# A change to a kernel

A Trainium2 kernel in raw Bass. Each change is traced through the code before it is run; then its result is given, and at the end why.

## The inputs

The reference program's inputs, by name, type and shape:

~~~text
L0_attn_x: float32 [16, 512, 256]
L0_attn_w_q: float32 [256, 256]
L0_attn_w_k: float32 [16, 256]
L0_attn_w_v: float32 [16, 256]
L0_attn_w_out: float32 [256, 256]
L0_attn_softmax_scale: float32 [1]
L0_ffn_W1: float32 [1024, 256]
L0_ffn_b1: float32 [1024]
L0_ffn_W2: float32 [256, 1024]
L0_ffn_b2: float32 [256]
L1_attn_A_log: float32 [128]
L1_attn_B_w: float32 [128, 256]
L1_attn_B_b: float32 [128]
L1_attn_C_w: float32 [256, 128]
L1_attn_C_b: float32 [256]
L1_attn_norm_g: float32 [256]
L1_attn_norm_b: float32 [256]
L1_attn_ff1_w: float32 [128, 384]
L1_attn_ff1_b: float32 [128]
L1_attn_ff2_w: float32 [128, 384]
L1_attn_ff2_b: float32 [128]
L1_attn_ta_w: float32 [128, 384]
L1_attn_ta_b: float32 [128]
L1_attn_tb_w: float32 [128, 384]
L1_attn_tb_b: float32 [128]
L1_attn_out_w: float32 [256, 128]
L1_attn_out_b: float32 [256]
L1_ffn_weight: float32 [256, 256]
L1_ffn_bias: float32 [256]
~~~

## The kernel

This version passes the check below. Parts that the changes do not touch are left out, as marked.

~~~python
from contextlib import ExitStack
import numpy as np
import concourse.bass as bass
from concourse import mybir
ALU = mybir.AluOpType
ACT = mybir.ActivationFunctionType
AX_X = mybir.AxisListType.X
F32 = mybir.dt.float32
BF16 = mybir.dt.bfloat16
FP8 = mybir.dt.float8e4
P = 128
BLOCK_POS = 32
GROUP = P // BLOCK_POS
TICKS = 16
STEPS = 8
LN_EPS = 1e-5
FP6_MAX = 7.5
QBLOCK = 32
LEAD_Q = 2
LEAD_ATTN = 0
LEAD_FFN = -1
LEAD_SSM = -2
LEAD_REC = -6
LEAD_OUT = -7
LEAD_LAST = -8
BANK_USES = (
    (LEAD_LAST, LEAD_FFN, LEAD_FFN, LEAD_FFN, LEAD_FFN, LEAD_FFN, 1, LEAD_OUT),
    (LEAD_Q, LEAD_Q, LEAD_SSM, LEAD_SSM, LEAD_OUT, LEAD_SSM, LEAD_FFN, LEAD_FFN),
)
G0_LAST, G0_OT, G0_ATT, G0_PROJ, G0_X1T, G0_FFN1, G0_NM, G0_XDT = range(8)
G1_XT, G1_Q, G1_XNT, G1_B, G1_OUT, G1_XPART, G1_FFN1, G1_FFN2 = range(8)
def block_net(nc, x, w_q, w_k, w_v, w_out, softmax_scale, W1, b1, W2, b2, A_log, B_w, B_b, C_w, C_b,
              norm_g, norm_b, ff1_w, ff1_b, ff2_w, ff2_b, ta_w, ta_b, tb_w, tb_b, out_w, out_b,
              ffn_w, ffn_bias, q_dram, m_dram, x2_dram, out):
    B, S, D = x.shape
    DK = w_k.shape[0]
    H = D // DK
    F = W1.shape[0]
    N = A_log.shape[0]
    NB = S // BLOCK_POS
    R = B // GROUP
    TILES = NB * R
    KT = D // P
    TT = S // P
    FT = F // P
    HG = H // 4
    SPLIT = 6 * DK
    AUG = SPLIT + 2
    GW = 3 * B
    assert (KT, TT, R, H, DK, N, STEPS * R) == (2, 4, 4, 16, 16, P, BLOCK_POS)
    FIRST, LAST = -LEAD_Q, TILES - 1 - LEAD_LAST
    MAIN0, MAIN1 = 2, NB - 1
    def live(m):
        return not isinstance(m, int) or 0 <= m < TILES
    def uses_before(bank, n):
        lo = n if isinstance(n, int) else MAIN0 * R
        count = sum(0 <= t + lead < TILES for t in range(FIRST, lo) for lead in BANK_USES[bank])
        return count if isinstance(n, int) else count + (n - lo) * len(BANK_USES[bank])
    def use(bank, n, which):
        return uses_before(bank, n) + sum(live(n + lead) for lead in BANK_USES[bank][:which])
    def wait(eng, sem, count):
        if not (isinstance(count, int) and count <= 0):
            eng.wait_ge(sem, count)
    def settle(eng):
        eng.sem_inc(settled[eng.engine], 1)
    with ExitStack() as ctx:
        def sb(name, shape, dt=F32):
            return ctx.enter_context(nc.sbuf_tensor(name, shape, dt))
        def sem(name):
            return ctx.enter_context(nc.semaphore(name))
        def bank(name):
            return ctx.enter_context(nc.psum_tensor(name, [P, 512], F32))
        max_bank = [bank("max_bank0"), bank("max_bank1")]
        score_bank = [bank("score_bank0"), bank("score_bank1")]
        value_bank = bank("value_bank")
        gate_bank = bank("gate_bank")
        gen_bank = [bank("gen_bank0"), bank("gen_bank1")]
        setup_bank = max_bank + score_bank
        ident = sb("ident", [P, P])
# ... lines 80 to 90 left out
        gcT = sb("gcT", [P, 3, P])
        ghT = sb("ghT", [P, 3, P])
        owT = sb("owT", [P, D])
        wdT = sb("wdT", [P, KT, D])
        NROW = FT + 1 + 4 + 3 * KT + 1
        rows = sb("rows", [NROW, P])
        cols = sb("cols", [P, NROW])
        C_B1, C_BB, C_G, C_CB, C_NB, C_NG, C_A = 0, FT, FT + 1, FT + 5, FT + 5 + KT, FT + 5 + 2 * KT, FT + 5 + 3 * KT
        scale_col = sb("scale_col", [P, 1])
        b2_row = sb("b2_row", [P, D])
        ob_row = sb("ob_row", [P, D])
        fb_row = sb("fb_row", [P, D])
        bias_b = sb("bias_b", [P, 1])
        bias_g = sb("bias_g", [P, 4])
        keep_hi = sb("keep_hi", [P, 2])
        from_row = sb("from_row", [P, 8])
        apow = sb("apow", [P, S])
        ainv = sb("ainv", [P, S])
        small = sb("small", [P, 32])
        kaug = sb("kaug", [AUG, B, S], BF16)
        vaug = sb("vaug", [P, B, TT, 32])
# ... lines 112 to 127 left out
        x1T = sb("x1T", [P, KT, P])
        hT = sb("hT", [P, FT, P])
        x2r = sb("x2r", [P, D])
        x2 = sb("x2", [P, D])
        x2s = sb("x2s", [P, D])
        xn = sb("xn", [P, D])
        xnT = sb("xnT", [P, KT, P])
        bs = sb("bs", [P, GROUP, BLOCK_POS])
        csum = sb("csum", [P, GROUP, BLOCK_POS])
        carry = sb("carry", [P, R, GROUP])
        states = sb("states", [P, P])
        xpart = sb("xpart", [P, 2, BLOCK_POS, 3, B])
        gates = sb("gates", [P, GW])
        diff = sb("diff", [P, B])
        mixed = sb("mixed", [P, B])
        hseq = sb("hseq", [P, 2, STEPS, B])
        x2f = sb("x2f", [P, D])
        x3r = sb("x3r", [P, D])
# ... lines 146 to 181 left out
        const_made = sem("const_made")
        setup_dve = sem("setup_dve")
        setup_act = sem("setup_act")
        turned = sem("turned")
        turned_out = sem("turned_out")
        product = sem("product")
        scale_sum = sem("scale_sum")
        keep_made = sem("keep_made")
        product_out = sem("product_out")
        xk_loaded = [sem("xk_loaded0"), sem("xk_loaded1")]
        xk_turned = sem("xk_turned")
        xk_copied = sem("xk_copied")
        k_made = sem("k_made")
        v_made = sem("v_made")
        v_kept = sem("v_kept")
        k_step = sem("k_step")
# ... lines 198 to 207 left out
        filled = [sem("filled0"), sem("filled1")]
        emptied = [sem("emptied0"), sem("emptied1")]
# ... lines 210 to 224 left out
        ssm_step = sem("ssm_step")
        rec_preact = sem("rec_preact")
        tanh_done = sem("tanh_done")
        mix_step = sem("mix_step")
        h_done = sem("h_done")
# ... lines 230 to 255 left out
        for f in range(FT):
            for k in range(KT):
                turns += [(raw_1[:, f, k * P:(k + 1) * P], P, P, w1T[:, k, f * P:(f + 1) * P], one, ("w1", 3))]
        for f in range(FT):
            for m in range(KT):
                turns += [(raw_2[:, m, f * P:(f + 1) * P], P, P, w2T[:, f, m * P:(m + 1) * P], one, ("w2", 4))]
        GATES_MIXED, F_QUANTISED, W1_TERNARY, W2_TERNARY, DVE_SETUP = 3, 11, 17, 23, 42
        KEEP_STEPS = 10
        block = ctx.enter_context(nc.Block())
        def run_times(eng, tile_time):
            def one_block(c, rs=range(R)):
                for r in rs:
                    tile_time(c, r, c * R + r)
            one_block(-1, range(R - LEAD_Q, R))
            for c in range(MAIN0):
                one_block(c)
            with eng.Fori(MAIN0, MAIN1) as c:
                one_block(c)
            for c in range(MAIN1, LAST // R + 1):
                one_block(c)
        @block.sync
        def _(sp):
            sp.dma_start(rows[0:FT, :], b1.rearrange("(r p) -> r p", p=P)).then_inc(loaded["rows"], 16)
            sp.dma_start(rows[C_BB:C_BB + 1, :], B_b.rearrange("(r p) -> r p", p=P)).then_inc(loaded["rows"], 16)
            for g, v in enumerate((ff1_b, ff2_b, ta_b, tb_b)):
# ... lines 281 to 301 left out
            def load_x(c, r, m):
                for g in range(GROUP):
                    sp.dma_start(xt[g * BLOCK_POS:(g + 1) * BLOCK_POS, r, :],
                                 x[r * GROUP + g, bass.ds(c * BLOCK_POS, BLOCK_POS), :]).then_inc(x_loaded, 16)
# ... lines 306 to 376 left out
        def _(pe):
# ... lines 378 to 381 left out
            def turn(j):
                src, rn, cn, _, _, (key, st) = turns[j]
                if key not in seen:
                    seen.add(key)
                    pe.wait_ge(loaded[key], need[key])
                    wait(pe, setup_dve, stage[st])
                wait(pe, turned_out, j - 3)
                pe.transpose(setup_bank[j % 4][0:cn, 0:rn], src, ident[0:rn, 0:rn]).then_inc(turned, 1)
# ... lines 390 to 425 left out
                        last = pe.matmul(score_bank[1][:, t * DK:(t + 1) * DK], xTk[:, k, t * P:(t + 1) * P], wvT[:, k, :],
                                         start=(k == 0), stop=(k == KT - 1))
                last.then_inc(v_made, 1)
            pe.wait_ge(v_kept, B)
            pe.wait_ge(k_step, 4 * B)
            pe.wait_ge(setup_dve, DVE_SETUP)
            def tile_time(c, r, n):
                for t in range(TICKS):
                    u, tt = divmod(t, 4)
                    z = TICKS * n + t
                    m = n + LEAD_REC
                    if live(m):
                        if t == 0:
                            cm, rm = (c - 1 if r >= 2 else c - 2), (r + 2) % R
                            pe.wait_ge(emptied[1], uses_before(1, n))
                            wait(pe, tanh_done, STEPS * m)
                            par = cm % 2
                            pe.matmul(gate_bank[:, 0:STEPS * GW], ident[:, :],
                                      xpart[:, bass.ds(par, 1), rm * STEPS:(rm + 1) * STEPS, :, :].rearrange("p a s g b -> p (a s g b)"),
                                      start=True, stop=False, skip_group_check=True)
                        if t % 2 == 0:
                            k = t // 2
                            wait(pe, h_done, STEPS * m + k)
                            prev = hseq[:, r % 2, k - 1, :] if k else hseq[:, (r + 1) % 2, STEPS - 1, :]
                            for g in range(3):
                                last = pe.matmul(gate_bank[:, k * GW + g * B:k * GW + (g + 1) * B], ghT[:, g, :], prev,
                                                 start=False, stop=True, skip_group_check=True)
                            last.then_inc(rec_preact, 1)
                    um = (u + 1) % 4
                    m = n + 1 if u < 3 else n + 2
                    if live(m):
                        slot, b = (r + m_lead(u)) % R, 4 * ((r + m_lead(u)) % R) + um
                        w = TICKS * m + 4 * um + tt
                        if um == 0 and tt == 0:
                            pe.wait_ge(q_ordered, m + 1)
                        wait(pe, max_taken, w - 1)
                        pe.matmul(max_bank[tt % 2][:, :], qaug[0:SPLIT, slot, um, 4 * tt:4 * tt + 4, :].rearrange("p h s -> p (h s)"),
                                  kaug[0:SPLIT, b, :], start=True, stop=True).then_inc(max_scores, 1)
                    if live(n):
                        if t == 0:
                            pe.wait_ge(nm_placed, 16 * (n + 1))
                        wait(pe, exp_done, z - 1)
                        pe.matmul(score_bank[t % 2][:, :], kaug[:, 4 * r + u, tt * P:(tt + 1) * P],
                                  qaug[:, r, u, :, :].rearrange("p h s -> p (h s)"), start=True, stop=True).then_inc(scores_ready, 1)
                    mv, rv, tv = (n, r, t - 2) if t >= 2 else (n - 1, (r - 1) % R, t + 14)
                    if live(mv):
                        uv, ttv = divmod(tv, 4)
                        if tv == 0:
                            wait(pe, values_out, mv)
                        pe.wait_ge(exp_done, TICKS * mv + tv + 1)
                        for g in range(4):
                            last = pe.matmul(value_bank[32 * g:32 * g + 32, :].rearrange("p (k t) -> p k t", k=HG)[:, :, uv * BLOCK_POS:(uv + 1) * BLOCK_POS],
                                             vaug[:, 4 * rv + uv, ttv, :],
                                             probs[:, tv % 4, :].rearrange("p (k g s) -> p k g s", k=HG, g=4)[:, :, g, :],
                                             start=(ttv == 0), stop=(ttv == TT - 1), tile_position=(0, 32 * g))
                        last.then_inc(pv_done, 1)
                    general(c, r, n, t)
            def m_lead(u):
                return 1 if u < 3 else 2
            def general(c, r, n, t):
                g0, g1 = gen_bank
                def take(bank, which):
                    wait(pe, emptied[bank], use(bank, n, which))
                def turn_tile(dst, src):
                    for k in range(KT):
                        last = pe.transpose(dst[:, k * P:(k + 1) * P], src[:, k * P:(k + 1) * P], ident[:, :])
                    return last
                if t == 0 and live(n + LEAD_Q):
                    m = n + LEAD_Q
                    take(1, G1_XT)
                    pe.wait_ge(x_loaded, 64 * (m + 1))
                    turn_tile(g1, xt[:, (r + 2) % R, :]).then_inc(filled[1], 1)
                if t == 1 and live(n + LEAD_LAST):
                    take(0, G0_LAST)
# ... lines 500 to 522 left out
                if t == 6 and live(n + LEAD_SSM):
                    take(1, G1_B)
                    for k in range(KT):
                        last = pe.matmul(g1[:, 0:P], bwgT[:, k, :], xnT[:, k, :], start=(k == 0), stop=(k == KT - 1))
                    last.then_inc(filled[1], 1)
                if t == 7 and live(n + LEAD_FFN):
                    take(0, G0_PROJ)
                    for k in range(KT):
                        last = pe.matmul(g0[:, 0:D], attT[:, k, :], woT[:, k, :], start=(k == 0), stop=(k == KT - 1))
                    last.then_inc(filled[0], 1)
                if t == 8 and live(n + LEAD_OUT):
                    take(1, G1_OUT)
                    pe.wait_ge(h_done, STEPS * (n + LEAD_OUT + 1))
                    pe.matmul(g1[:, 0:D], hseq[:, (r + 1) % 2, :, :], owT[:, :], start=True, stop=True).then_inc(filled[1], 1)
                if t == 9 and live(n + LEAD_FFN):
                    take(0, G0_X1T)
                    pe.wait_ge(ln_done[LN1], n + LEAD_FFN + 1)
                    turn_tile(g0, x1).then_inc(filled[0], 1)
                if t == 10 and live(n + LEAD_SSM):
                    take(1, G1_XPART)
                    pe.wait_ge(ssm_step, 6 * (n + LEAD_SSM + 1))
                    for g in range(3):
                        last = pe.matmul(g1[:, g * P:(g + 1) * P], gcT[:, g, :], states[:, :], start=True, stop=True)
                    last.then_inc(filled[1], 1)
                if t in (11, 13) and live(n + LEAD_FFN):
                    half = (t - 11) // 2
                    take(half, G0_FFN1 if half == 0 else G1_FFN1)
                    for f in range(4):
                        for k in range(KT):
                            last = pe.matmul(gen_bank[half][:, f * P:(f + 1) * P], w1T[:, k, (4 * half + f) * P:(4 * half + f + 1) * P],
                                             x1T[:, k, :], start=(k == 0), stop=(k == KT - 1))
                    last.then_inc(filled[half], 1)
                if t == 12 and live(n + 1):
                    take(0, G0_NM)
                    pe.wait_ge(max_taken, TICKS * (n + 2))
                    pe.transpose(g0[0:16, 0:P], nmax[:, (r + 1) % 2, :], ident[:, :]).then_inc(filled[0], 1)
                if t == 14 and live(n + LEAD_OUT):
                    take(0, G0_XDT)
                    pe.wait_ge(xd_ready, n + LEAD_OUT + 1)
                    turn_tile(g0, xd).then_inc(filled[0], 1)
                if t == 15 and live(n + LEAD_FFN):
                    take(1, G1_FFN2)
                    pe.wait_ge(emptied[0], use(0, n, G0_FFN1) + 1)
                    for f in range(FT):
                        last = pe.matmul(g1[:, 0:D], hT[:, f, :], w2T[:, f, :], start=(f == 0), stop=(f == FT - 1))
                    last.then_inc(filled[1], 1)
            run_times(pe, tile_time)
        @block.scalar
        def _(act):
            act.wait_ge(loaded["bcast"], 64)
            act.wait_ge(const_made, 6)
            for j, (_, rn, cn, dst, scale, _) in enumerate(turns):
                act.wait_ge(turned, j + 1)
                src = setup_bank[j % 4][0:cn, 0:rn]
                dsts = dst if isinstance(dst, list) else [dst]
                for d in dsts:
                    d, s = d if isinstance(d, tuple) else (d, scale)
                    last = act.activation(d, src, ACT.Copy, scale=s)
                last.then_inc(turned_out, 1)
                if j == 0:
                    act.wait_ge(turned_out, 1)
                    act.activation(small[:, 0:1], cols[:, C_A:C_A + 1], ACT.Exp, scale=-1.0).then_inc(setup_act, 1)
            act.wait_ge(product, 1)
            act.activation(gcT[:, :, :], value_bank[:, 0:3 * P].rearrange("p (g n) -> p g n", g=3), ACT.Copy).then_inc(product_out, 1)
            for b in range(B):
                act.wait_ge(xk_turned, b + 1)
                wait(act, v_made, b)
                for k in range(KT):
                    act.activation(xTk[:, k, :], gen_bank[k][:, :], ACT.Copy).then_inc(xk_copied, 1)
                act.wait_ge(k_made, b + 1)
                wait(act, k_step, 4 * b)
                act.activation(khi[0:SPLIT, :], score_bank[0][0:SPLIT, :], ACT.Copy).then_inc(k_step, 1)
                act.wait_ge(v_made, b + 1)
                act.activation(vaug[:, b, :, 0:DK], score_bank[1][:, 0:TT * DK].rearrange("p (t d) -> p t d", t=TT), ACT.Copy).then_inc(v_kept, 1)
            def tile_time(c, r, n):
                g0, g1 = gen_bank
                for t in range(TICKS):
                    z = TICKS * n + t
                    m = n + LEAD_REC
                    if live(m) and t % 2 == 0:
                        k = t // 2
                        act.wait_ge(rec_preact, STEPS * m + k + 1)
                        act.activation(gates[:, :], gate_bank[:, k * GW:(k + 1) * GW], ACT.Tanh).then_inc(tanh_done, 1)
                    if live(n):
                        act.wait_ge(scores_ready, z + 1)
                        wait(act, pv_done, z - 3)
                        act.activation(probs[:, t % 4, :], score_bank[t % 2][:, :], ACT.Exp).then_inc(exp_done, 1)
                    if t == 0 and live(n + LEAD_Q):
                        act.wait_ge(filled[1], use(1, n, G1_XT) + 1)
                        act.activation(xTq[:, :, :], g1[:, 0:D].rearrange("p (k t) -> p k t", k=KT), ACT.Copy).then_inc(emptied[1], 1)
                    if t == 1 and live(n + LEAD_FFN):
                        m = n + LEAD_FFN
                        act.wait_ge(pv_done, TICKS * (m + 1))
                        act.activation(oT[:, :, :], value_bank[:, :].rearrange("p (k t) -> p k t", k=HG), ACT.Copy).then_inc(values_out, 1)
                    if t == 2 and live(n + LEAD_Q):
                        m = n + LEAD_Q
                        act.wait_ge(filled[1], use(1, n, G1_Q) + 1)
                        wait(act, q_stored, 16 * m)
                        act.activation(qpiece[:, 0, :, :], g1[:, 0:D].rearrange("p (k t) -> p k t", k=KT), ACT.Copy).then_inc(q_hi, 1)
                    if t == 4 and live(n + LEAD_SSM):
                        act.wait_ge(filled[1], use(1, n, G1_XNT) + 1)
                        act.activation(xnT[:, :, :], g1[:, 0:D].rearrange("p (k t) -> p k t", k=KT), ACT.Copy).then_inc(emptied[1], 1)
                    if t == 5 and live(n + LEAD_FFN):
                        act.wait_ge(filled[0], use(0, n, G0_ATT) + 1)
                        act.activation(attT[:, :, :], g0[:, 0:D].rearrange("p (k t) -> p k t", k=KT), ACT.Copy).then_inc(emptied[0], 1)
                    if t == 9 and live(n + LEAD_FFN):
                        act.wait_ge(filled[0], use(0, n, G0_X1T) + 1)
                        act.activation(x1T[:, :, :], g0[:, 0:D].rearrange("p (k t) -> p k t", k=KT), ACT.Copy).then_inc(emptied[0], 1)
                    if t == 11 and live(n + LEAD_OUT):
                        m = n + LEAD_OUT
                        act.wait_ge(qin_ready, m + 1)
                        wait(act, xd_ready, m)
                        settle(act)
                        act.activation(q8[:, :], qin[:, :], ACT.Copy, bias=-2.0 ** -27, saturate=False).then_inc(q8_ready, 1)
                    if t in (11, 13) and live(n + LEAD_FFN):
                        half = (t - 11) // 2
                        m = n + LEAD_FFN
                        act.wait_ge(filled[half], use(half, n, G0_FFN1 if half == 0 else G1_FFN1) + 1)
                        for f in range(4):
                            ft = 4 * half + f
                            last = act.activation(hT[:, ft, :], gen_bank[half][:, f * P:(f + 1) * P], ACT.Gelu, bias=cols[:, C_B1 + ft:C_B1 + ft + 1])
                        last.then_inc(emptied[half], 1)
                    if t == 14 and live(n + LEAD_OUT):
                        act.wait_ge(filled[0], use(0, n, G0_XDT) + 1)
                        act.activation(xdT[:, :, :], g0[:, 0:D].rearrange("p (k t) -> p k t", k=KT), ACT.Copy).then_inc(emptied[0], 1)
            run_times(act, tile_time)
        @block.vector
        def _(dve):
            made = [0]
            def link(ins):
                made[0] += 1
                ins.then_inc(setup_dve, 1)
                dve.wait_ge(setup_dve, made[0])
            dve.memset(ones[:, :], 1.0).then_inc(const_made, 1)
            dve.memset(neg_half[:, :], -0.5).then_inc(const_made, 1)
            dve.memset(hseq[:, :, :, :], 0.0).then_inc(const_made, 1)
            dve.memset(carry[:, :, :], 0.0).then_inc(const_made, 1)
            dve.memset(vaug[:, :, :, :], 1.0).then_inc(const_made, 1)
            dve.memset(kaug[96:AUG, :, :], 1.0).then_inc(const_made, 1)
            dve.wait_ge(const_made, 6)
            dve.wait_ge(loaded["g"], 64)
            link(dve.tensor_scalar(raw_g[:, 2, :], raw_g[:, 2, :], 0.5, None, ALU.mult))
            link(dve.tensor_scalar(raw_g[:, 3, :], raw_g[:, 3, :], 0.05, None, ALU.mult))
            link(dve.tensor_tensor(raw_g[:, 2, :], raw_g[:, 2, :], raw_g[:, 3, :], ALU.add))
            assert made[0] == GATES_MIXED
            dve.wait_ge(loaded["f"], 16)
# ... lines 669 to 706 left out
            dve.wait_ge(product_out, 1)
            link(dve.tensor_tensor(bias_b[:, :], gate_bank[:, 0:1], cols[:, C_BB:C_BB + 1], ALU.add))
            link(dve.tensor_scalar(small[:, 20:21], cols[:, C_G + 2:C_G + 3], 0.05, None, ALU.mult))
            link(dve.tensor_scalar(small[:, 21:22], cols[:, C_G + 3:C_G + 4], 0.5, None, ALU.mult))
            link(dve.tensor_tensor(cols[:, C_G + 2:C_G + 3], small[:, 20:21], small[:, 21:22], ALU.add))
            link(dve.tensor_tensor(bias_g[:, 0:3], gate_bank[:, 1:4], cols[:, C_G:C_G + 3], ALU.add))
            assert made[0] == DVE_SETUP, made[0]
            dve.wait_ge(keep_made, KEEP_STEPS)
            for b in range(B):
                dve.wait_ge(k_step, 4 * b + 1)
                dve.scalar_tensor_tensor(out=kres[0:SPLIT, :], in0=khi[0:SPLIT, :], scalar=keep_hi[0:SPLIT, 0:1],
                                         in1=score_bank[0][0:SPLIT, :], op0=ALU.mult, op1=ALU.add).then_inc(k_step, 1)
                dve.wait_ge(k_step, 4 * b + 2)
                dve.tensor_copy(kmid[0:SPLIT, :], kres[0:SPLIT, :]).then_inc(k_step, 1)
                dve.wait_ge(k_step, 4 * b + 3)
                dve.scalar_tensor_tensor(out=kaug[0:SPLIT, b, :], in0=kmid[0:SPLIT, :], scalar=keep_hi[0:SPLIT, 1:2],
                                         in1=kres[0:SPLIT, :], op0=ALU.mult, op1=ALU.add).then_inc(k_step, 1)
            def ln_first(i, m, src, res, sem_emptied=None):
                dve.bn_stats(stats[:, i, :], src[:, :]).then_inc(ln_stats[i], 1)
                dve.wait_ge(ln_stats[i], 2 * m + 1)
                settle(dve)
                dve.bn_aggr(meanvar[:, i, :], stats[:, i, :]).then_inc(ln_stats[i], 1)
            def ln_second(i, m, src, dst):
                dve.wait_ge(ln_rstd[i], m + 1)
                dve.tensor_scalar(dst[:, :], src[:, :], meanvar[:, i, 0:1], rstd[:, i:i + 1], ALU.subtract, ALU.mult).then_inc(ln_done[i], 1)
            def tile_time(c, r, n):
                g0, g1 = gen_bank
                def residual(bank, which, dst, add):
                    u = use(bank, n, which)
                    dve.wait_ge(filled[bank], u + 1)
                    dve.tensor_tensor(dst[:, :], gen_bank[bank][:, 0:D], add, ALU.add).then_inc(emptied[bank], 1)
                    dve.wait_ge(emptied[bank], u + 1)
                for t in range(TICKS):
                    u, tt = divmod(t, 4)
                    um = (u + 1) % 4
                    m = n + 1 if u < 3 else n + 2
                    if live(m):
                        lead = 1 if u < 3 else 2
                        w = TICKS * m + 4 * um + tt
                        dve.wait_ge(max_scores, w + 1)
                        dve.tensor_reduce(nmax[:, (r + lead) % 2, 4 * um + tt:4 * um + tt + 1], max_bank[tt % 2][:, :],
                                          AX_X, ALU.max, negate=True).then_inc(max_taken, 1)
                    m = n + LEAD_REC
                    if live(m) and t % 2 == 0:
                        k = t // 2
                        j = STEPS * m + k
                        dve.wait_ge(tanh_done, j + 1)
                        dve.tensor_tensor(diff[:, :], gates[:, B:2 * B], gates[:, 0:B], ALU.subtract).then_inc(mix_step, 1)
                        dve.wait_ge(mix_step, 2 * j + 1)
                        dve.scalar_tensor_tensor(out=mixed[:, :], in0=gates[:, 2 * B:3 * B], scalar=1.0, in1=diff[:, :],
                                                 op0=ALU.add, op1=ALU.mult).then_inc(mix_step, 1)
                        dve.wait_ge(mix_step, 2 * j + 2)
                        dve.scalar_tensor_tensor(out=hseq[:, r % 2, k, :], in0=gates[:, 0:B], scalar=2.0, in1=mixed[:, :],
                                                 op0=ALU.mult, op1=ALU.add).then_inc(h_done, 1)
                    if t == 0 and live(n + LEAD_SSM):
                        m = n + LEAD_SSM
# ... lines 763 to 784 left out
                    if t == 3 and live(n + LEAD_FFN):
# ... lines 786 to 791 left out
                        dve.tensor_tensor(att[:, :].rearrange("p (h d) -> p h d", h=H), heads[:, :, 0:DK],
                                          rsum[:, :].unsqueeze(2).to_broadcast([P, H, DK]), ALU.mult).then_inc(emptied[0], 1)
                    if t == 6 and live(n + LEAD_SSM):
                        m = n + LEAD_SSM
                        cm, rm = (c if r >= 2 else c - 1), (r + 2) % R
                        dve.wait_ge(filled[1], use(1, n, G1_B) + 1)
                        now = lambda tab: tab[:, bass.ds(cm * BLOCK_POS, BLOCK_POS)].unsqueeze(1).to_broadcast([P, GROUP, BLOCK_POS])
                        dve.scalar_tensor_tensor(out=bs[:, :, :], in0=g1[:, 0:P].rearrange("p (g s) -> p g s", g=GROUP), scalar=bias_b[:, 0:1],
                                                 in1=now(ainv), op0=ALU.add, op1=ALU.mult).then_inc(emptied[1], 1)
                        dve.wait_ge(emptied[1], use(1, n, G1_B) + 1)
                        for g in range(GROUP):
                            dve.tensor_tensor_scan(csum[:, g, :], ones[:, 0:BLOCK_POS], bs[:, g, :], carry[:, rm, g:g + 1],
                                                   ALU.mult, ALU.add).then_inc(ssm_step, 1)
                        dve.wait_ge(ssm_step, 6 * m + 4)
                        dve.tensor_copy(carry[:, rm, :], csum[:, :, BLOCK_POS - 1:BLOCK_POS].rearrange("p g o -> p (g o)")).then_inc(ssm_step, 1)
                        dve.tensor_tensor(states[:, :].rearrange("p (g s) -> p g s", g=GROUP), csum[:, :, :], now(apow), ALU.mult).then_inc(ssm_step, 1)
                        dve.wait_ge(ssm_step, 6 * m + 6)
                    if t == 7 and live(n + LEAD_FFN):
                        m = n + LEAD_FFN
                        residual(0, G0_PROJ, x1r, xt[:, (r - 1) % R, :])
                        ln_first(LN1, m, x1r, None)
                    if t == 8 and live(n + LEAD_FFN):
                        ln_second(LN1, n + LEAD_FFN, x1r, x1)
                    if t == 8 and live(n + LEAD_OUT):
                        m = n + LEAD_OUT
                        dve.wait_ge(x2f_loaded, 16 * STEPS * (m + 1))
                        residual(1, G1_OUT, x3r, x2f[:, :])
                        ln_first(LN3, m, x3r, None)
                    if t == 9 and live(n + LEAD_OUT):
# ... lines 821 to 824 left out
                        dve.tensor_reduce(qscale[:, 0, :], x3[:, :].rearrange("p (j i) -> p j i", i=QBLOCK), AX_X, ALU.max,
                                          apply_absolute_value=True).then_inc(quant_step, 1)
                        dve.wait_ge(quant_step, step + 1)
                        dve.tensor_scalar(qscale[:, 0, :], qscale[:, 0, :], 1.0 / FP6_MAX, 1e-30, ALU.mult, ALU.max).then_inc(quant_step, 1)
                        dve.wait_ge(quant_step, step + 2)
                        dve.reciprocal(qscale[:, 1, :], qscale[:, 0, :]).then_inc(quant_step, 1)
                        dve.wait_ge(quant_step, step + 3)
                        dve.tensor_scalar(qscale[:, 1, :], qscale[:, 1, :], 1.0 / 64, None, ALU.mult).then_inc(quant_step, 1)
                        dve.tensor_scalar(qscale[:, 2, :], qscale[:, 0, :], 64.0, None, ALU.mult).then_inc(quant_step, 1)
                        dve.wait_ge(quant_step, step + 5)
                    if t == 10 and live(n + LEAD_SSM):
                        m = n + LEAD_SSM
                        cm, rm = (c if r >= 2 else c - 1), (r + 2) % R
                        ux = use(1, n, G1_XPART)
                        dve.wait_ge(filled[1], ux + 1)
                        for g in range(3):
                            dst = xpart[:, bass.ds(cm % 2, 1), :, g, rm * GROUP:(rm + 1) * GROUP].rearrange("p a s b -> p b (a s)")
                            last = dve.tensor_scalar(dst, g1[:, g * P:(g + 1) * P].rearrange("p (b s) -> p b s", b=GROUP),
                                                     bias_g[:, g:g + 1], None, ALU.add)
                        last.then_inc(emptied[1], 1)
                    if t == 11 and live(n + LEAD_Q):
                        m = n + LEAD_Q
                        dve.wait_ge(q_placed, 96 * (m + 1))
                        wait(dve, scores_ready, TICKS * (m - R + 1))
                        settle(dve)
                        dve.tensor_copy(qaug[0:SPLIT, (r + 2) % R, :, :, :].rearrange("p u h s -> p h u s"),
                                        qstage[:, :, :].rearrange("p h (u s) -> p h u s", u=GROUP)).then_inc(q_ordered, 1)
                    if t == 12 and live(n + 1):
                        m = n + 1
                        un = use(0, n, G0_NM)
                        dve.wait_ge(filled[0], un + 1)
                        wait(dve, nm_stored, 16 * m)
                        dve.tensor_copy(nmT[:, 0, :], g0[0:16, 0:P]).then_inc(nm_split, 1)
                        dve.wait_ge(nm_split, m + 1)
                        dve.tensor_tensor(nmT[:, 1, :], g0[0:16, 0:P], nmT[:, 0, :], ALU.subtract).then_inc(emptied[0], 1)
                    if t == 15 and live(n + LEAD_FFN):
                        m = n + LEAD_FFN
# ... lines 862 to 885 left out
            def inv_std(i, m):
                pool.wait_ge(ln_stats[i], 2 * m + 2)
                settle(pool)
                pool.tensor_scalar(veps[:, i:i + 1], meanvar[:, i, 1:2], LN_EPS, None, ALU.add).then_inc(ln_eps[i], 1)
                pool.wait_ge(ln_eps[i], m + 1)
                pool.tensor_tensor(rstd[:, i:i + 1], veps[:, i:i + 1], neg_half[:, :], ALU.pow).then_inc(ln_rstd[i], 1)
            def tile_time(c, r, n):
                if live(n + LEAD_SSM):
                    inv_std(LNI, n + LEAD_SSM)
                if live(n + LEAD_LAST):
                    inv_std(LN4, n + LEAD_LAST)
                if live(n + LEAD_Q):
                    m = n + LEAD_Q
                    pool.wait_ge(emptied[1], use(1, n, G1_Q) + 1)
                    wait(pool, q_stored, 16 * m)
                    settle(pool)
                    pool.tensor_copy(qpiece[:, 1, :, :], qrest[:, :, :]).then_inc(q_mid, 1)
                    pool.wait_ge(q_mid, m + 1)
                    pool.tensor_tensor(qpiece[:, 2, :, :], qrest[:, :, :], qpiece[:, 1, :, :], ALU.subtract).then_inc(q_split, 1)
                if live(n + LEAD_FFN):
                    m = n + LEAD_FFN
                    inv_std(LN1, m)
                    pool.wait_ge(ln_done[LN1], m + 1)
                    wait(pool, ln_stats[LN2], 2 * m)
                    pool.tensor_tensor(x1b[:, :], x1[:, :], b2_row[:, :], ALU.add).then_inc(x1b_ready, 1)
                if live(n + LEAD_OUT):
                    m = n + LEAD_OUT
                    inv_std(LN3, m)
                    pool.wait_ge(ln_done[LN3], m + 1)
                    pool.wait_ge(quant_step, 5 * (m + 1))
                    blocks = lambda a: a[:, :].rearrange("p (j i) -> p j i", i=QBLOCK)
                    spread = lambda i: qscale[:, i, :].unsqueeze(2).to_broadcast([P, D // QBLOCK, QBLOCK])
                    wait(pool, q8_ready, m)
                    pool.tensor_tensor(blocks(qin), blocks(x3), spread(1), ALU.mult).then_inc(qin_ready, 1)
                    wait(pool, ln_stats[LN4], 2 * m)
                    pool.tensor_tensor(x3b[:, :], x3[:, :], fb_row[:, :], ALU.add).then_inc(x3b_ready, 1)
                    pool.wait_ge(q8_ready, m + 1)
                    settle(pool)
                    pool.tensor_tensor(blocks(xd), blocks(q8), spread(2), ALU.mult).then_inc(xd_ready, 1)
                if live(n + LEAD_FFN):
                    inv_std(LN2, n + LEAD_FFN)
            run_times(pool, tile_time)
_INS = ["L0_attn_x", "L0_attn_w_q", "L0_attn_w_k", "L0_attn_w_v", "L0_attn_w_out", "L0_attn_softmax_scale",
# ... lines 929 to 932 left out
def build(nc, *args):
    B, S, D = args[0].shape
    q_dram = nc.dram_tensor("q_pieces", [3, D // P, P, P], BF16, kind="Internal").ap()
    m_dram = nc.dram_tensor("max_pieces", [2, 16, P], BF16, kind="Internal").ap()
    x2_dram = nc.dram_tensor("residual", [B, S, D], F32, kind="Internal").ap()
    block_net(nc, *args[:-1], q_dram, m_dram, x2_dram, args[-1])
def kernel(**inputs):
# ... lines 940 to 943 left out
    for name in _INS:
        a = np.ascontiguousarray(inputs[name])
        arrays[f"in_{name}"] = a
        args.append(nc.dram_tensor(f"in_{name}", a.shape, mybir.dt.from_np(a.dtype), kind="ExternalInput").ap())
    args.append(nc.dram_tensor("out_0", arrays["in_L0_attn_x"].shape, F32, kind="ExternalOutput").ap())
# ... lines 949 to 952 left out
~~~

## The check

Each version is built for the chip and then run in the instruction-level simulator with its race detector on. The run must end, and the outputs must be finite and agree with the reference within bounds. A version can fail by a data race, a semaphore race, a deadlock, NaN or inf, wrong values, a read of memory that it has not written, or a refusal by the build. The simulator fills memory that was never written with NaN and refuses most reads of bytes that still belong to an earlier tile.

## Change 1, to the kernel above

~~~diff
--- before.py
+++ after.py
@@ -24,11 +24,12 @@
 LEAD_OUT = -7
 LEAD_LAST = -8
 BANK_USES = (
-    (LEAD_LAST, LEAD_FFN, LEAD_FFN, LEAD_FFN, LEAD_FFN, LEAD_FFN, 1, LEAD_OUT),
-    (LEAD_Q, LEAD_Q, LEAD_SSM, LEAD_SSM, LEAD_OUT, LEAD_SSM, LEAD_FFN, LEAD_FFN),
+    (LEAD_LAST, LEAD_FFN, LEAD_FFN, LEAD_FFN, LEAD_FFN, 1, LEAD_FFN, LEAD_OUT),
+    (LEAD_Q, LEAD_Q, LEAD_SSM, LEAD_SSM, LEAD_OUT, LEAD_FFN, LEAD_FFN),
 )
-G0_LAST, G0_OT, G0_ATT, G0_PROJ, G0_X1T, G0_FFN1, G0_NM, G0_XDT = range(8)
-G1_XT, G1_Q, G1_XNT, G1_B, G1_OUT, G1_XPART, G1_FFN1, G1_FFN2 = range(8)
+G0_LAST, G0_OT, G0_ATT, G0_PROJ, G0_X1T, G0_NM, G0_FFN1, G0_XDT = range(8)
+G1_XT, G1_Q, G1_XNT, G1_B, G1_OUT, G1_FFN1, G1_FFN2 = range(7)
+REC_TICKS = (0, 2, 5, 8, 10, 12, 14, 15)
 def block_net(nc, x, w_q, w_k, w_v, w_out, softmax_scale, W1, b1, W2, b2, A_log, B_w, B_b, C_w, C_b,
               norm_g, norm_b, ff1_w, ff1_b, ff2_w, ff2_b, ta_w, ta_b, tb_w, tb_b, out_w, out_b,
               ffn_w, ffn_bias, q_dram, m_dram, x2_dram, out):
@@ -102,6 +103,11 @@
         fb_row = sb("fb_row", [P, D])
         bias_b = sb("bias_b", [P, 1])
         bias_g = sb("bias_g", [P, 4])
+        bias_piece = sb("bias_piece", [P, 3, 3])
+        bias_rest = sb("bias_rest", [P, 2, 3])
+        bias_bf = sb("bias_bf", [P, 2, 3], BF16)
+        bias_rows = sb("bias_rows", [3, 3, P], BF16)
+        ones_bf = sb("ones_bf", [3, P], BF16)
         keep_hi = sb("keep_hi", [P, 2])
         from_row = sb("from_row", [P, 8])
         apow = sb("apow", [P, S])
@@ -135,8 +141,7 @@
         bs = sb("bs", [P, GROUP, BLOCK_POS])
         csum = sb("csum", [P, GROUP, BLOCK_POS])
         carry = sb("carry", [P, R, GROUP])
-        states = sb("states", [P, P])
-        xpart = sb("xpart", [P, 2, BLOCK_POS, 3, B])
+        states = sb("states", [P, 2, BLOCK_POS, B])
         gates = sb("gates", [P, GW])
         diff = sb("diff", [P, B])
         mixed = sb("mixed", [P, B])
@@ -188,6 +193,8 @@
         scale_sum = sem("scale_sum")
         keep_made = sem("keep_made")
         product_out = sem("product_out")
+        bias_turned = sem("bias_turned")
+        bias_rows_made = sem("bias_rows_made")
         xk_loaded = [sem("xk_loaded0"), sem("xk_loaded1")]
         xk_turned = sem("xk_turned")
         xk_copied = sem("xk_copied")
@@ -259,7 +266,7 @@
         for f in range(FT):
             for m in range(KT):
                 turns += [(raw_2[:, m, f * P:(f + 1) * P], P, P, w2T[:, f, m * P:(m + 1) * P], one, ("w2", 4))]
-        GATES_MIXED, F_QUANTISED, W1_TERNARY, W2_TERNARY, DVE_SETUP = 3, 11, 17, 23, 42
+        GATES_MIXED, F_QUANTISED, W1_TERNARY, W2_TERNARY, DVE_SETUP = 3, 11, 17, 23, 48
         KEEP_STEPS = 10
         block = ctx.enter_context(nc.Block())
         def run_times(eng, tile_time):
@@ -429,28 +436,18 @@
             pe.wait_ge(v_kept, B)
             pe.wait_ge(k_step, 4 * B)
             pe.wait_ge(setup_dve, DVE_SETUP)
+            for g in range(3):
+                last = pe.transpose(value_bank[0:3, g * P:(g + 1) * P], bias_piece[:, g, :], ident[:, :])
+            last.then_inc(bias_turned, 1)
+            pe.wait_ge(bias_rows_made, 1)
             def tile_time(c, r, n):
                 for t in range(TICKS):
                     u, tt = divmod(t, 4)
                     z = TICKS * n + t
-                    m = n + LEAD_REC
-                    if live(m):
-                        if t == 0:
-                            cm, rm = (c - 1 if r >= 2 else c - 2), (r + 2) % R
-                            pe.wait_ge(emptied[1], uses_before(1, n))
-                            wait(pe, tanh_done, STEPS * m)
-                            par = cm % 2
-                            pe.matmul(gate_bank[:, 0:STEPS * GW], ident[:, :],
-                                      xpart[:, bass.ds(par, 1), rm * STEPS:(rm + 1) * STEPS, :, :].rearrange("p a s g b -> p (a s g b)"),
-                                      start=True, stop=False, skip_group_check=True)
-                        if t % 2 == 0:
-                            k = t // 2
-                            wait(pe, h_done, STEPS * m + k)
-                            prev = hseq[:, r % 2, k - 1, :] if k else hseq[:, (r + 1) % 2, STEPS - 1, :]
-                            for g in range(3):
-                                last = pe.matmul(gate_bank[:, k * GW + g * B:k * GW + (g + 1) * B], ghT[:, g, :], prev,
-                                                 start=False, stop=True, skip_group_check=True)
-                            last.then_inc(rec_preact, 1)
+                    if t == 0 and live(n + LEAD_REC):
+                        input_part(c, r, n)
+                    if t in REC_TICKS[:-1]:
+                        step(c, r, n, REC_TICKS.index(t))
                     um = (u + 1) % 4
                     m = n + 1 if u < 3 else n + 2
                     if live(m):
@@ -480,6 +477,28 @@
                                              start=(ttv == 0), stop=(ttv == TT - 1), tile_position=(0, 32 * g))
                         last.then_inc(pv_done, 1)
                     general(c, r, n, t)
+            def input_part(c, r, n):
+                cm, rm = (c - 1 if r >= 2 else c - 2), (r + 2) % R
+                par = cm % 2
+                wait(pe, ssm_step, 6 * R * (cm + 1))
+                wait(pe, tanh_done, STEPS * (n + LEAD_REC))
+                gate = gate_bank[:, 0:STEPS * GW].rearrange("p (k g b) -> p g k b", k=STEPS, g=3)
+                for g in range(3):
+                    pe.matmul(gate[:, g, :, :], bias_rows[:, g, :], ones_bf[:, :].rearrange("a (k b) -> a k b", k=STEPS),
+                              start=True, stop=False, skip_group_check=True)
+                    pe.matmul(gate[:, g, :, :], gcT[:, g, :],
+                              states[:, bass.ds(par, 1), rm * STEPS:(rm + 1) * STEPS, :].rearrange("p a s b -> p (a s) b"),
+                              start=False, stop=False, skip_group_check=True)
+            def step(c, r, n, k):
+                m = n + LEAD_REC
+                if not live(m):
+                    return
+                wait(pe, h_done, STEPS * m + k)
+                prev = hseq[:, r % 2, k - 1, :] if k else hseq[:, (r + 1) % 2, STEPS - 1, :]
+                for g in range(3):
+                    last = pe.matmul(gate_bank[:, k * GW + g * B:k * GW + (g + 1) * B], ghT[:, g, :], prev,
+                                     start=False, stop=True, skip_group_check=True)
+                last.then_inc(rec_preact, 1)
             def m_lead(u):
                 return 1 if u < 3 else 2
             def general(c, r, n, t):
@@ -538,14 +557,8 @@
                     take(0, G0_X1T)
                     pe.wait_ge(ln_done[LN1], n + LEAD_FFN + 1)
                     turn_tile(g0, x1).then_inc(filled[0], 1)
-                if t == 10 and live(n + LEAD_SSM):
-                    take(1, G1_XPART)
-                    pe.wait_ge(ssm_step, 6 * (n + LEAD_SSM + 1))
-                    for g in range(3):
-                        last = pe.matmul(g1[:, g * P:(g + 1) * P], gcT[:, g, :], states[:, :], start=True, stop=True)
-                    last.then_inc(filled[1], 1)
                 if t in (11, 13) and live(n + LEAD_FFN):
-                    half = (t - 11) // 2
+                    half = 1 if t == 11 else 0
                     take(half, G0_FFN1 if half == 0 else G1_FFN1)
                     for f in range(4):
                         for k in range(KT):
@@ -564,13 +577,17 @@
                     take(1, G1_FFN2)
                     pe.wait_ge(emptied[0], use(0, n, G0_FFN1) + 1)
                     for f in range(FT):
+                        if f == FT // 2:
+                            step(c, r, n, STEPS - 1)
                         last = pe.matmul(g1[:, 0:D], hT[:, f, :], w2T[:, f, :], start=(f == 0), stop=(f == FT - 1))
                     last.then_inc(filled[1], 1)
+                elif t == 15:
+                    step(c, r, n, STEPS - 1)
             run_times(pe, tile_time)
         @block.scalar
         def _(act):
             act.wait_ge(loaded["bcast"], 64)
-            act.wait_ge(const_made, 6)
+            act.wait_ge(const_made, 7)
             for j, (_, rn, cn, dst, scale, _) in enumerate(turns):
                 act.wait_ge(turned, j + 1)
                 src = setup_bank[j % 4][0:cn, 0:rn]
@@ -594,13 +611,15 @@
                 act.activation(khi[0:SPLIT, :], score_bank[0][0:SPLIT, :], ACT.Copy).then_inc(k_step, 1)
                 act.wait_ge(v_made, b + 1)
                 act.activation(vaug[:, b, :, 0:DK], score_bank[1][:, 0:TT * DK].rearrange("p (t d) -> p t d", t=TT), ACT.Copy).then_inc(v_kept, 1)
+            act.wait_ge(bias_turned, 1)
+            act.activation(bias_rows[:, :, :], value_bank[0:3, 0:3 * P].rearrange("a (g n) -> a g n", g=3), ACT.Copy).then_inc(bias_rows_made, 1)
             def tile_time(c, r, n):
                 g0, g1 = gen_bank
                 for t in range(TICKS):
                     z = TICKS * n + t
                     m = n + LEAD_REC
-                    if live(m) and t % 2 == 0:
-                        k = t // 2
+                    if live(m) and t in REC_TICKS:
+                        k = REC_TICKS.index(t)
                         act.wait_ge(rec_preact, STEPS * m + k + 1)
                         act.activation(gates[:, :], gate_bank[:, k * GW:(k + 1) * GW], ACT.Tanh).then_inc(tanh_done, 1)
                     if live(n):
@@ -634,14 +653,13 @@
                         wait(act, xd_ready, m)
                         settle(act)
                         act.activation(q8[:, :], qin[:, :], ACT.Copy, bias=-2.0 ** -27, saturate=False).then_inc(q8_ready, 1)
-                    if t in (11, 13) and live(n + LEAD_FFN):
-                        half = (t - 11) // 2
-                        m = n + LEAD_FFN
-                        act.wait_ge(filled[half], use(half, n, G0_FFN1 if half == 0 else G1_FFN1) + 1)
-                        for f in range(4):
-                            ft = 4 * half + f
-                            last = act.activation(hT[:, ft, :], gen_bank[half][:, f * P:(f + 1) * P], ACT.Gelu, bias=cols[:, C_B1 + ft:C_B1 + ft + 1])
-                        last.then_inc(emptied[half], 1)
+                    if t == 13 and live(n + LEAD_FFN):
+                        for half in (1, 0):
+                            act.wait_ge(filled[half], use(half, n, G0_FFN1 if half == 0 else G1_FFN1) + 1)
+                            for f in range(4):
+                                ft = 4 * half + f
+                                last = act.activation(hT[:, ft, :], gen_bank[half][:, f * P:(f + 1) * P], ACT.Gelu, bias=cols[:, C_B1 + ft:C_B1 + ft + 1])
+                            last.then_inc(emptied[half], 1)
                     if t == 14 and live(n + LEAD_OUT):
                         act.wait_ge(filled[0], use(0, n, G0_XDT) + 1)
                         act.activation(xdT[:, :, :], g0[:, 0:D].rearrange("p (k t) -> p k t", k=KT), ACT.Copy).then_inc(emptied[0], 1)
@@ -659,7 +677,8 @@
             dve.memset(carry[:, :, :], 0.0).then_inc(const_made, 1)
             dve.memset(vaug[:, :, :, :], 1.0).then_inc(const_made, 1)
             dve.memset(kaug[96:AUG, :, :], 1.0).then_inc(const_made, 1)
-            dve.wait_ge(const_made, 6)
+            dve.memset(ones_bf[:, :], 1.0).then_inc(const_made, 1)
+            dve.wait_ge(const_made, 7)
             dve.wait_ge(loaded["g"], 64)
             link(dve.tensor_scalar(raw_g[:, 2, :], raw_g[:, 2, :], 0.5, None, ALU.mult))
             link(dve.tensor_scalar(raw_g[:, 3, :], raw_g[:, 3, :], 0.05, None, ALU.mult))
@@ -710,6 +729,12 @@
             link(dve.tensor_scalar(small[:, 21:22], cols[:, C_G + 3:C_G + 4], 0.5, None, ALU.mult))
             link(dve.tensor_tensor(cols[:, C_G + 2:C_G + 3], small[:, 20:21], small[:, 21:22], ALU.add))
             link(dve.tensor_tensor(bias_g[:, 0:3], gate_bank[:, 1:4], cols[:, C_G:C_G + 3], ALU.add))
+            link(dve.tensor_copy(bias_bf[:, 0, :], bias_g[:, 0:3]))
+            link(dve.tensor_copy(bias_piece[:, :, 0], bias_bf[:, 0, :]))
+            link(dve.tensor_tensor(bias_rest[:, 0, :], bias_g[:, 0:3], bias_piece[:, :, 0], ALU.subtract))
+            link(dve.tensor_copy(bias_bf[:, 1, :], bias_rest[:, 0, :]))
+            link(dve.tensor_copy(bias_piece[:, :, 1], bias_bf[:, 1, :]))
+            link(dve.tensor_tensor(bias_piece[:, :, 2], bias_rest[:, 0, :], bias_piece[:, :, 1], ALU.subtract))
             assert made[0] == DVE_SETUP, made[0]
             dve.wait_ge(keep_made, KEEP_STEPS)
             for b in range(B):
@@ -747,8 +772,8 @@
                         dve.tensor_reduce(nmax[:, (r + lead) % 2, 4 * um + tt:4 * um + tt + 1], max_bank[tt % 2][:, :],
                                           AX_X, ALU.max, negate=True).then_inc(max_taken, 1)
                     m = n + LEAD_REC
-                    if live(m) and t % 2 == 0:
-                        k = t // 2
+                    if live(m) and t in REC_TICKS:
+                        k = REC_TICKS.index(t)
                         j = STEPS * m + k
                         dve.wait_ge(tanh_done, j + 1)
                         dve.tensor_tensor(diff[:, :], gates[:, B:2 * B], gates[:, 0:B], ALU.subtract).then_inc(mix_step, 1)
@@ -804,7 +829,7 @@
                                                    ALU.mult, ALU.add).then_inc(ssm_step, 1)
                         dve.wait_ge(ssm_step, 6 * m + 4)
                         dve.tensor_copy(carry[:, rm, :], csum[:, :, BLOCK_POS - 1:BLOCK_POS].rearrange("p g o -> p (g o)")).then_inc(ssm_step, 1)
-                        dve.tensor_tensor(states[:, :].rearrange("p (g s) -> p g s", g=GROUP), csum[:, :, :], now(apow), ALU.mult).then_inc(ssm_step, 1)
+                        dve.tensor_tensor(states[:, bass.ds(cm % 2, 1), :, rm * GROUP:(rm + 1) * GROUP].rearrange("p a s g -> p g (a s)"), csum[:, :, :], now(apow), ALU.mult).then_inc(ssm_step, 1)
                         dve.wait_ge(ssm_step, 6 * m + 6)
                     if t == 7 and live(n + LEAD_FFN):
                         m = n + LEAD_FFN
@@ -832,16 +857,6 @@
                         dve.tensor_scalar(qscale[:, 1, :], qscale[:, 1, :], 1.0 / 64, None, ALU.mult).then_inc(quant_step, 1)
                         dve.tensor_scalar(qscale[:, 2, :], qscale[:, 0, :], 64.0, None, ALU.mult).then_inc(quant_step, 1)
                         dve.wait_ge(quant_step, step + 5)
-                    if t == 10 and live(n + LEAD_SSM):
-                        m = n + LEAD_SSM
-                        cm, rm = (c if r >= 2 else c - 1), (r + 2) % R
-                        ux = use(1, n, G1_XPART)
-                        dve.wait_ge(filled[1], ux + 1)
-                        for g in range(3):
-                            dst = xpart[:, bass.ds(cm % 2, 1), :, g, rm * GROUP:(rm + 1) * GROUP].rearrange("p a s b -> p b (a s)")
-                            last = dve.tensor_scalar(dst, g1[:, g * P:(g + 1) * P].rearrange("p (b s) -> p b s", b=GROUP),
-                                                     bias_g[:, g:g + 1], None, ALU.add)
-                        last.then_inc(emptied[1], 1)
                     if t == 11 and live(n + LEAD_Q):
                         m = n + LEAD_Q
                         dve.wait_ge(q_placed, 96 * (m + 1))
~~~

### Trace

1. Hunks, in order.
 - `BANK_USES`: bank 0 puts the NM use before FFN1; bank 1 loses XPART and has seven uses. `REC_TICKS` is new.
 - New SBUF: `bias_piece`, `bias_rest`, `bias_bf`, `bias_rows`, `ones_bf`. `states` becomes [P, 2, 32, 16]; `xpart` goes.
 - New semaphores `bias_turned`, `bias_rows_made`. `DVE_SETUP` goes from 42 to 48.
 - PE setup: three transposes into `value_bank`. The recurrence moves to `input_part` and `step` on `gate_bank`; XPART is removed; FFN1 halves swap ticks; step 7 sits inside FFN2.
 - ACT: `const_made` 7, copy to `bias_rows`, tanh at `REC_TICKS`, both Gelu halves at t=13.
 - DVE: one memset, six linked bias instructions, mix at `REC_TICKS`, `states` write by parity, XPART block removed.

2. Bias setup. `link` adds one increment and a wait after every instruction, so the six additions give 42+6=48, matching `DVE_SETUP`. `bias_bf[:, 0, :]` is written before `bias_piece[:, :, 0]` reads it, then `bias_rest[:, 0, :]`, then the second piece, then the third. All of `bias_piece` is written before PE passes `pe.wait_ge(setup_dve, DVE_SETUP)`. `bias_rest[:, 1, :]` is never written and never read. Closed.

3. Does the use of `value_bank` at setup collide with ACT's earlier read into `gcT`? DVE waits `product_out` before its last links, and PE waits for 48 links, so that read is over. ACT copies [3, 3, 128] after `bias_turned`, and PE waits `bias_rows_made` before `tile_time`, so the value matmuls come later. PSUM is read by ACT, which is allowed. Closed by `pe.wait_ge(bias_rows_made, 1)`.

4. `ones_bf` is memset as the seventh `const_made` increment. DVE waits for 7 before its first link, so PE's wait for 48 also covers it. ACT's wait became 7. Any `const_made` wait in the omitted lines cannot be judged.

5. Bank counts. Bank 1 per full time: XT, Q, XNT, B, OUT, FFN1 (t=11), FFN2 (t=15), seven uses in tick order. Bank 0: NM at t=12, FFN1 at t=13, XDT at t=14, in the order of the tuple. ACT empties half 1, then half 0, at t=13; PE's XDT at t=14 takes bank 0 after that. FFN2 waits for both banks: `take(1, G1_FFN2)` follows half 1, and `pe.wait_ge(emptied[0], use(0, n, G0_FFN1) + 1)` covers half 0. No cycle: PE's t=12 NM needs the t=9 X1T use emptied, and ACT does that at t=9. Closed.

6. `states`. At time n, `input_part` handles m=n-6. For n=6 (c=1, r=2): cm=0, rm=0, wait `6 * R * (cm + 1)`=24. Tiles 0 to 3 run their SSM at times 2 to 5, giving six increments each, 24 at time 5, t=6. The wait can be met one time earlier than it is needed. For n=10: cm=1, wait 48, met by tiles 4 to 7 at times 6 to 9.
 Could a later write land under a read? Parity 0 is written again for block 2, tile 8, at time 10, t=6. The last block-0 read is at time 9, t=0. DVE has by then passed tanh waits for m=4, whose `rec_preact` follows those matmuls on PE; the Trainium skill's tensor-engine page says matmuls start and complete in program order. Closed by `dve.wait_ge(tanh_done, j + 1)`.

7. Recurrence pacing. `REC_TICKS` has eight entries, used identically by ACT and DVE; PE runs steps 0 to 6 in its tick loop and step 7 at t=15, on either branch. Step 7 waits `h_done` 8m+7, made by DVE at t=14. ACT's tanh at t=15 waits for `rec_preact` 8m+8, issued in the middle of FFN2; the waits of PE before it need only the exp of t=14, the max of t=14 and the Gelu of t=13. No cycle. Step 7 writes `gate_bank` while the FFN2 group is open in `gen_bank[1]`; the banks differ.

8. Operand shapes of `input_part`. GW=48, so 8*48=384 columns, one bank. `gate[:, g, :, :]` is [128, 8, 16] with steps 48 and 1, covering columns k*48+16g to +15. `bias_rows[:, g, :]` is [3, 128] and the ones are [3, 8, 16]; `gcT[:, g, :]` is [128, 128] and the states slice is [128, 8, 16]. The sizes agree. `gate_bank` was last read by tanh of m-1, closed by `wait(pe, tanh_done, STEPS * (n + LEAD_REC))`.

9. Accumulation flags. The removed code had one `start=True` matmul over all 384 columns, followed only by `start=False`. The new loop issues, for each g, a bias matmul with `start=True`, then a states matmul with `start=False`, all three in one bank. Does a later start damage an earlier g? The skill's PSUM page states that a first matmul clears the written bits of the entire 2 KiB bank on the quadrants written, leaving data in place, and that a matmul without the flag overwrites where the bit is clear.
 By hand, all 128 partitions:
 - g=0 bias: bits clear, then set on columns k*48+0..15. g=0 states: adds. Sum right.
 - g=1 bias: the whole bank's bits clear, g=0 columns included; bits set on k*48+16..31. States adds.
 - g=2 bias: bits clear again, g=0 and g=1 included; set on k*48+32..47. States adds.
 After the loop only the g=2 columns have their bits set.

10. What follows? `step` for k=0 writes `gate_bank[:, k * GW + g * B:k * GW + (g + 1) * B]` with `start=False`. For g=0 and g=1 the bits are clear, so `ghT` times `prev` replaces bias plus input. For g=2 it adds. Each column gets only one `step` matmul, so nothing restores the input. For m=0, k=0, `prev` is the zeroed `hseq`, so g=0 and g=1 become 0 instead of bias plus gc·states. The same happens for k=1 to 7 and every m, including the last tile.
 Does any line prevent it? No line clears and refills the bits. Nothing is NaN: the replaced sums are finite.

11. Effect on the output. `diff` is `gates[:, B:2 * B]` minus `gates[:, 0:B]`, and `hseq` is twice `gates[:, 0:B]` plus `mixed`. Both tanh inputs for g=0 and g=1 lose their input terms, so from m=0 on `hseq` stays zero (tanh(0)=0 gives `diff`=0, `mixed`=0). The OUT matmul on `hseq` then adds nothing to `x3r`. That is a lost branch of the network, far beyond rounding.

12. Weighing. Steps 2 to 8 find no ordering, counting or memory fault in the printed lines. Steps 9 to 11 give a fault that is certain on every schedule, since it follows from PE's program order, and it stays finite. The forecast is that the run ends and the outputs disagree with the reference.

Verdict before the run: it gives wrong values (chance of passing: 6 in 100).

### Result

The version failed with a data race.

~~~text
RaceCondition: Single-core race (core 0)
READ(x1T) without proper synchronization with prior op WRITE(x1T) which is Activation instruction #178, but this READ is only synchronized with Activation instructions through #177.
Prior Instruction I-7109 : ACT Activation wait:S[filled0]>=6 out=[dt.float32@x1T_set:[[256, 128], [1, 256]]] in=[dt.float32@gen_bank0_set:[[512, 128], [1, 256]], 0, 1, 0] func=ActivationFunctionType.Copy  update:S[emptied0]++1
Current Instruction I-2450 :  PE Matmult wait:S[emptied1]>=8 out=[dt.float32@gen_bank1_set:[[512, 128], [1, 128]]] in=[dt.float32@x1T_set:[[256, 128], [1, 128]], dt.float32@w1T_set+512:[[2048, 128], [1, 128]]] start_tensor_calc=True stop_tensor_calc=False tile_size=(128, 128) tile_position=(0, 0) 
~~~

## Trying a fix

The message pairs ACT's copy into `x1T` (`filled0`>=6, adding to `emptied0`) with PE's first FFN1 matmul, which waits only for `emptied1`>=8. Both are tile 0 at n=1. Bank 0 has two NM uses, then OT, ATT, PROJ, so X1T is its sixth. Bank 1 has four times of XT and Q, eight. The change set `half = 1 if t == 11 else 0`. Formerly t=11 took bank 0, and that take also covered `x1T`; bank 1's count does not. A repair must wait for `emptied[0]` past `G0_X1T` there; the t=13 take still covers half 0. Steps 9 to 11 name a second fault: each bias matmul's `start=True` clears the bank's written bits. Only g=0 may clear them; later groups then overwrite clear columns and keep every bit set.

~~~diff
--- before.py
+++ after.py
@@ -486,5 +486,5 @@
                 for g in range(3):
                     pe.matmul(gate[:, g, :, :], bias_rows[:, g, :], ones_bf[:, :].rearrange("a (k b) -> a k b", k=STEPS),
-                              start=True, stop=False, skip_group_check=True)
+                              start=(g == 0), stop=False, skip_group_check=True)
                     pe.matmul(gate[:, g, :, :], gcT[:, g, :],
                               states[:, bass.ds(par, 1), rm * STEPS:(rm + 1) * STEPS, :].rearrange("p a s b -> p (a s) b"),
@@ -560,4 +560,6 @@
                 if t in (11, 13) and live(n + LEAD_FFN):
                     half = 1 if t == 11 else 0
+                    if half == 1:
+                        pe.wait_ge(emptied[0], use(0, n, G0_X1T) + 1)
                     take(half, G0_FFN1 if half == 0 else G1_FFN1)
                     for f in range(4):
~~~

At n=1 the new wait is 5+1=6, exactly the increment of the copy into `x1T`. ACT makes that copy at t=9 without needing anything PE issues at t=11, so no cycle appears, and NM's increment of `emptied[0]` follows the wait. With one clear per tile, all 384 columns hold bias plus input before `step` adds to them. The remaining risk is a fault in the moved recurrence or in left-out lines that the early race hid; it looks moderate. Chance of passing: 82 in 100.

The patched version passed the check.

The pass confirms that the two edits together satisfy the check; the patched version was not run on a chip. The wait cures the race and gives up no needed overlap, since the t=11 matmuls must read that tile's `x1T`. It could equally stand after `take(half, ...)`, before the matmuls. The swap of halves and the new recurrence stay. No run tested `start=(g == 0)` alone, so its need rests on steps 9 to 11.

## Why change 1 failed

A bank's count orders an SBUF buffer only where the count cannot be reached before the copy that writes the buffer has completed. Here that holds for a count of `emptied[0]` that includes the copy's own increment. The rule comes from the message and the code. In the original, half 0's take at t=11 made that wait, and half 1 followed it on PE.

No other printed PE wait covers the copy: at t=11 `pe.wait_ge(exp_done, TICKS * mv + tv + 1)` has tv=9, and ACT issues the copy after that tick's exp.

A chip could be harmed: the Trainium skill's overview says engines run in parallel and synchronise only through semaphores, so PE can read a stale or half-written `x1T`.

For the second fault, the rule is that groups still to be added to in the same bank and quadrants may have their written bits cleared once, before the first of them, as follows from step 9.

The trace in hindsight. Step 5 went wrong. It treated the swapped halves only as uses of two banks, closed on "Bank counts", and never asked who writes `x1T`, which both halves read. It even noted that t=12 waits for the X1T use; that left t=11 uncovered. Following `x1T[:, k, :]` back to `emptied[0]` would have shown it.

Step 7 is one tick off: at t=15 the exp and max waits reach tick 13, not 14. Its conclusion of no cycle stands. The same count at t=11 gives tick 9, just short of the copy.

Steps 9 to 11 found a second fault. It was not run on its own: the failing run stopped at time 1, and the recurrence first runs at time 6. So it was not the first failure, and step 12's finding of no ordering fault was false. The patched version mends both.

To carry over. When a change swaps the order of two stages that share an input, find the wait that covered that input's writer and check that the stage now first still makes it; a bank's wait may have been covering an SBUF buffer as well.
